# A change to a kernel

A Trainium2 kernel in raw Bass. Each change is traced through the code before it is run; then its result is given, and at the end why.

## The inputs

From the reference program:

~~~python
kernel_name = 'mk_gnn_resnorm_d4_gnn_r16_58fa3b'
~~~

The reference program's inputs, by name, type and shape:

~~~text
x: float32 [6250, 128]
src: int32 [100000]
dst: int32 [100000]
edge_weight: float32 [100000]
L0_gnn_W1: float32 [128, 128]
L0_gnn_b1: float32 [128]
L0_gnn_W2: float32 [128, 128]
L0_gnn_b2: float32 [128]
L0_gnn_W3: float32 [128, 128]
L0_gnn_b3: float32 [128]
L1_gnn_Wl: float32 [128, 128]
L1_gnn_bl: float32 [128]
L1_gnn_Wr: float32 [128, 128]
L1_gnn_br: float32 [128]
L1_gnn_We: float32 [1, 128]
L1_gnn_att: float32 [4, 32]
L1_gnn_bias: float32 [128]
L2_gnn_Wl1: float32 [128, 256]
L2_gnn_bl1: float32 [256]
L2_gnn_Wr1: float32 [128, 256]
L2_gnn_Wl2: float32 [256, 128]
L2_gnn_bl2: float32 [128]
L2_gnn_Wr2: float32 [256, 128]
L3_gnn_W1: float32 [128, 128]
L3_gnn_b1: float32 [128]
L3_gnn_W2: float32 [128, 128]
L3_gnn_b2: float32 [128]
~~~

## The kernel

This version passes the check below. Parts that the changes do not touch are left out, as marked.

~~~python
from contextlib import ExitStack
import concourse.bass as bass
from concourse import mybir
ALU = mybir.AluOpType
ACT = mybir.ActivationFunctionType
AX = mybir.AxisListType
F32 = mybir.dt.float32
I32 = mybir.dt.int32
U32 = mybir.dt.uint32
P = 128
U = 8
RING = 4
EPS = 1e-5
FAR = 1 << 20
def build(nc, x, src, dst, edge_weight, W1, b1, W2, b2, W3, b3, gWl, gbl, gWr, gbr, gWe, gatt, gbias,
          sWl1, sbl1, sWr1, sWl2, sbl2, sWr2, mW1, mb1, mW2, mb2, out):
    N, D = x.shape
    E = src.shape[0]
    H, HC = gatt.shape
    HID = sWl1.shape[1]
    TILES = -(-N // P)
    CHUNKS = -(-E // P)
    VISITS = -(-(CHUNKS + TILES - 1) // (U * RING)) * U * RING
    GROUPS = VISITS // U
    ROUNDS = GROUPS // RING
    VT = -(-VISITS // P)
    COLS = -(-E // (P * 16)) * 16
    EPAD = COLS * P
    CH2 = EPAD // P
    NPAD = TILES * P
    BINS = TILES + 1
    BINS2 = 2 * ROUNDS
    NODES_LAST = N - (TILES - 1) * P
    TW = TILES * P
    assert D == P and CH2 >= CHUNKS and COLS % 16 == 0
    ctx = ExitStack()
    with ctx:
        def sb(name, shape, dt=F32):
            return ctx.enter_context(nc.sbuf_tensor(name, shape, dt))
        def pb(name, shape, dt=F32):
            return ctx.enter_context(nc.psum_tensor(name, shape, dt))
        def sem(name):
            return ctx.enter_context(nc.semaphore(name))
        def dram(name, shape, dt=F32):
            return nc.dram_tensor(name, shape, dt, kind="Internal").ap()
# ... lines 46 to 51 left out
        BIG = 1e30
        BF = mybir.dt.bfloat16
# ... lines 54 to 62 left out
        X = sb("X", [P, TILES, D])
        EXT = H + H + 1
        GW = D + EXT
# ... lines 66 to 68 left out
        Y = big[:, TW:2 * TW].rearrange("p (t f) -> p t f", f=D)
        accG = big[:, 0:TILES * GW]
        ext = big[:, EXT0:EXT0 + VISITS * EXT].rearrange("p (v a) -> p v a", a=EXT)
        Z = sb("Z", [P, TILES, D])
        V = sb("V", [P, TILES, D])
# ... lines 74 to 77 left out
        idxA = sb("idxA", [P, VT * P], I32)
        relA = sb("relA", [P, VT * P])
        idxB = sb("idxB", [P, VT * P], I32)
# ... lines 81 to 86 left out
        TAIL = 3 * 2 * U
        rec_tail = sb("rec_tail", [P, TAIL, 2], I32)
        stage = sb("stage", [P, 6 * U], I32)
        W = sb("W", [P, 15, D])
# ... lines 91 to 129 left out
        s_staged = sem("s_staged")
# ... lines 131 to 134 left out
        s_mm = sem("s_mm")
        s_add = sem("s_add")
        s_tab = sem("s_tab")
# ... lines 138 to 141 left out
        s_scat = [sem("s_scat0"), sem("s_scat1")]
# ... lines 143 to 160 left out
        before, firsts_s = Zf[:, 6 * COLS + P:7 * COLS + P], Zi[0:1, 6 * COLS + P:7 * COLS + P]
# ... lines 162 to 175 left out
        def gsum(h, u):
            return banks[:, 4 * h + u // 3, (u % 3) * GW:(u % 3 + 1) * GW]
        msgf = rows_of[:, :, :, :].rearrange("p j u f -> p (j u f)")
        VP = VT * P
# ... lines 180 to 197 left out
        def pmv(h, n=7):
            return pm[:, h, 0:n * P].rearrange("p (t f) -> p t f", f=P)
        STAGES = [("broadcast A", 1), ("tvA", 1), ("relA", 1), ("idxA", 1), ("weights", 1), ("turn mW", 1)]
        BT = 7
        NB = TILES // BT
# ... lines 203 to 213 left out
        HC_N = -(-TW // 512)
        chunk_of_batch = lambda n: -(-(n + 1) * BT * P // 512) - 1
        HIDDEN = []
# ... lines 217 to 228 left out
        GO = ["halves", "firsts A", "cvA", "tvT A", "rows A", "degrees", "counts", "positions",
              "carry sources", "carries", "largest", "shifted", "self shifted",
              "firsts B", "cvB", "tvT B", "rows B"]
        UP = ["t0", "t1", "t2", "x1", "x_l", "x2", "p", "x3", "h3", "x4"]
        TABLES = ["t0", "t1", "t2", "x_l", "x2", "p", "x3", "h3"]
        def up(name, n=NB - 1):
            return UP.index(name) * NB + n + 1
        def stored(name):
            return (TABLES.index(name) + 1) * NB * 16
        def gathers_before(k):
            return k - (k > 4)
        def segments(cuts):
            at = [0, *sorted(cuts), ROUNDS]
            return list(zip(at, at[1:]))
        def go(name):
            return GO.index(name) + 1
        def tiles_of(engine, first):
            return nc.values_load_multi_w_load_instructions(
                tiles_row[0:1, bass.ds(first, U)], engines=[engine], min_val=0, max_val=TILES - 1,
                skip_runtime_bounds_check_because="t(v) is clipped to the last tile when the list is made")[1]
        @block.sync
        def _(sp):
            def row_layout(to, of, s):
                full = E // COLS
                sp.dma_start(to[0:full, :], of[0:full * COLS].rearrange("(p c) -> p c", c=COLS)).then_inc(s, 16)
                sp.dma_start(to[full:full + 1, 0:E - full * COLS],
                             of[full * COLS:E].rearrange("(p c) -> p c", p=1)).then_inc(s, 16)
# ... lines 256 to 264 left out
            sp.wait_ge(s_list, 48)
            with nc.allow_non_contiguous_dma(reason="the first key of each chunk"):
                sp.dma_start(firsts_i[:, 0:CH2], edge_key[:, 0:1].rearrange("c a -> a c")).then_inc(s_first, 16)
            sp.dma_start(X[:, 0:TILES - 1, :], x[0:(TILES - 1) * P, :].rearrange("(t p) f -> p t f", p=P)).then_inc(s_xin, 16)
# ... lines 269 to 277 left out
            for k, b in enumerate((b1, b2, b3, sbl2, mb1, mb2, gbl, gbr, gbias, gWe.rearrange("a b -> (a b)"), gatt.rearrange("a b -> (a b)"))):
                sp.dma_start(brow[:, k, :], b.rearrange("(a f) -> a f", a=1).to_broadcast([P, D])).then_inc(s_w, 16)
            with nc.allow_non_contiguous_dma(reason="256 numbers, one to a partition"):
                sp.dma_start(bcol[:, :], sbl1.rearrange("(a f) -> f a", a=2)).then_inc(s_w, 16)
            sp.wait_ge(s_go, go("tvT A"))
            for g in range(VT):
                sp.dma_start(tiles_row[0:1, g * P:(g + 1) * P], tvT[g:g + 1, :]).then_inc(s_tv, 16)
            def rows_out(k, n, buf):
                sp.dma_start(tab[k][n * BT * P:(n + 1) * BT * P, :].rearrange("(t p) f -> p t f", p=P),
                             buf[:, n * BT:(n + 1) * BT, :]).then_inc(s_tab, 16)
            def table(name, buf):
                for n in range(NB):
                    sp.wait_ge(s_up, up(name, n))
                    rows_out(TABLES.index(name), n, buf)
            table("t0", Y)
            table("t1", Y)
            table("t2", Y)
            table("x_l", Z)
            with sp.Fori(0, ROUNDS) as i:
                for j in range(RING):
                    sp.wait_ge(s_gath[j], i * (16 * U) + 16 * U * (3 * ROUNDS + 1))
                    sp.dma_start(gathered[bass.ds(i * (RING * P) + j * P, P), :].rearrange("p (u f) -> p u f", u=U), msg[:, j, :, :]).then_inc(s_store[j], 16)
            sp.wait_ge(s_add, U * GROUPS * 4 + 2 * U)
            sp.dma_start(Z[:, :, :], tab[3].rearrange("(t p) f -> p t f", p=P)).then_inc(s_xlback, 16)
            sp.wait_ge(s_go, go("shifted"))
            def read_back(a, z):
                with sp.Fori(a, z) as i:
                    for j in range(RING):
                        sp.wait_ge(s_mm, i * RING + (4 * GROUPS + j + 1))
                        sp.dma_start(msg[:, j, :, :], gathered[bass.ds(i * (RING * P) + j * P, P), :].rearrange("p (u f) -> p u f", u=U)).then_inc(s_back[j], 16)
            read_back(0, ROUNDS // 2)
            sp.dma_start(Z[:, :, :], tab[3].rearrange("(t p) f -> p t f", p=P)).then_inc(s_xlback, 16)
            read_back(ROUNDS // 2, ROUNDS)
            table("x2", X)
            for h in range(2):
                sp.wait_ge(s_scat[h], 16 * U * (COLS // (2 * U)))
            with nc.allow_non_contiguous_dma(reason="the first key of each chunk"):
                sp.dma_start(firsts_i[:, 0:CH2], pairs.rearrange("(c e) a -> c (e a)", e=P)[:, 0:1].rearrange("c a -> a c")).then_inc(s_first, 16)
            table("p", Y)
            sp.wait_ge(s_go, go("tvT B"))
            sp.wait_ge(s_add, U * GROUPS * 7 + 2 * U)
            for g in range(VT):
                sp.dma_start(tiles_row[0:1, g * P:(g + 1) * P], tvT[g:g + 1, :]).then_inc(s_tv, 16)
            table("x3", X)
            table("h3", Y)
            for n in range(NB):
                sp.wait_ge(s_up, up("x4", n))
                full = BT if n < NB - 1 else BT - 1
                sp.dma_start(out[n * BT * P:(n * BT + full) * P, :].rearrange("(t p) f -> p t f", p=P), X[:, n * BT:n * BT + full, :]).then_inc(s_out, 16)
            sp.dma_start(out[(TILES - 1) * P:N, :], X[0:NODES_LAST, TILES - 1, :]).then_inc(s_out, 16)
            sp.wait_ge(s_out, 16 * (NB + 1))
        @block.gpsimd
        def _(pool):
            pool.memset(dst_far, FAR).then_inc(s_const, 1)
            pool.memset(src_far, FAR).then_inc(s_const, 1)
            pool.memset(dst_zero, 0).then_inc(s_const, 1)
            pool.memset(src_zero, 0).then_inc(s_const, 1)
            pool.memset(w_row, 0.0).then_inc(s_const, 1)
            pool.memset(X[:, TILES - 1, :], 0.0).then_inc(s_const, 1)
            pool.memset(ident[:, :], 0.0).then_inc(s_const, 1)
            pool.memset(ones[:, :], 1.0).then_inc(s_const, 1)
            pool.memset(zeros[:, :], 0.0).then_inc(s_const, 1)
            pool.memset(epsb[:, :], EPS).then_inc(s_const, 1)
            pool.iota(iota_i, pattern=[[1, P]], base=0, channel_multiplier=0).then_inc(s_const, 1)
            pool.iota(chunk_no[:, :], pattern=[[1, COLS]], base=0, channel_multiplier=0, allow_small_or_imprecise_dtypes=True).then_inc(s_const, 1)
            pool.iota(vcol_i[:, :], pattern=[[P, VT]], base=0, channel_multiplier=1).then_inc(s_const, 1)
            pool.wait_ge(s_const, 13)
            pool.affine_select(out=ident[:, :], in_=ident[:, :], compare_op=ALU.not_equal, fill=1.0, base=0,
                               pattern=[[-1, P]], channel_multiplier=1).then_inc(s_const, 1)
            pool.affine_select(out=lower[:, :], in_=ones[:, :], compare_op=ALU.is_ge, fill=0.0, base=-1,
                               pattern=[[1, P]], channel_multiplier=-1).then_inc(s_const, 1)
            pool.wait_ge(s_go, go("cvA"))
            for g in range(VT):
                for a, of in enumerate((edge_key, edge_oth, edge_w)):
                    to = rows if a == 2 else rowsi
                    pool.indirect_dma_start(to[:, g, a, :], None, of[:, :],
                                            bass.IndirectOffsetOnAxis(ap=cvi[:, g:g + 1].bitcast(U32), axis=0)).then_inc(s_rows, 16)
            def gather_list_b():
                pool.wait_ge(s_go, go("cvB"))
                for g in range(VT):
                    pool.indirect_dma_start(prow[:, g, :, :].rearrange("p e a -> p (e a)"), None,
                                            pairs.rearrange("(c e) a -> c (e a)", e=P),
                                            bass.IndirectOffsetOnAxis(ap=cvi[:, g:g + 1].bitcast(U32), axis=0)).then_inc(s_rows, 16)
            def scatter(i, b):
                pool.wait_ge(s_scst, i * 2 + (b + 1))
                pool.sem_inc(s_pass, 1)
                for u in range(U):
                    pool.indirect_dma_start(pairs[:, :], bass.IndirectOffsetOnAxis(ap=scat_pos[:, b, u:u + 1].bitcast(U32), axis=0),
                                            scat_rec[:, b, u, :], None).then_inc(s_scat[b], 16)
            def walk(k, cuts={}):
                for a, z in segments(cuts):
                    if a:
                        cuts[a]()
                    with pool.Fori(a, z) as i:
                        for j in range(RING):
                            pool.wait_ge(s_staged, i * RING + (gathers_before(k) * GROUPS + j + 1))
                            pool.sem_inc(s_pass, 1)
                            for u in range(U):
                                pool.indirect_dma_start(msg[:, j, u, :], None, tab[gathers_before(k)][:, :],
                                                        bass.IndirectOffsetOnAxis(ap=stage[:, j * U + u:j * U + u + 1].bitcast(U32), axis=0)).then_inc(s_gath[j], 16)
            for k in range(4):
                walk(k)
            with pool.Fori(0, (COLS - TAIL) // (2 * U)) as i:
                for b in range(2):
                    scatter(i, b)
            pool.wait_ge(s_rectail, 1)
            for c in range(TAIL):
                pool.indirect_dma_start(pairs[:, :], bass.IndirectOffsetOnAxis(ap=posi[:, COLS - TAIL + c:COLS - TAIL + c + 1].bitcast(U32), axis=0),
                                        rec_tail[:, c, :], None).then_inc(s_scat[c // U % 2], 16)
            walk(5, {14: gather_list_b})
            for k in (6, 7, 8):
                walk(k)
        @block.scalar
        def _(act):
            def walk(k, idx):
                act.wait_ge(s_tab, 16 * NB * (gathers_before(k) + 1))
                with act.Fori(0, ROUNDS) as i:
                    for j in range(RING):
                        act.wait_ge(s_mm, i * RING + (k * GROUPS + j + 1))
                        act.copy(stage[:, j * U:(j + 1) * U], idx[:, bass.ds(i * (RING * U) + j * U, U)]).then_inc(s_staged, 1)
            def root(milestone, of, n):
                act.wait_ge(s_go, go(milestone))
                act.activation(of, of, ACT.Sqrt).then_inc(s_root, 1)
            def roots(m):
                for n in range(NB):
                    act.wait_ge(s_mean, m * NB + n + 1)
                    for t in range(n * BT, (n + 1) * BT):
                        last = act.activation(Y[:, t, :], Z[:, t, :], ACT.Square, bias=stat[:, 0, t:t + 1], accum_out=stat[:, 1, t:t + 1])
                    last.then_inc(s_square, 1)
                    act.wait_ge(s_square, m * NB + n + 1)
                    part = stat[:, 1, n * BT:(n + 1) * BT]
                    act.activation(part, part, ACT.Sqrt, bias=epsb[:, :], scale=1.0 / D).then_inc(s_root, 1)
            def rectified(k):
                for n in range(NB):
                    act.wait_ge(s_summed, k * NB + n + 1)
                    act.activation(Y[:, n * BT:(n + 1) * BT, :], Z[:, n * BT:(n + 1) * BT, :], ACT.Relu).then_inc(s_up, 1)
            root("degrees", dinv[:, :], 0)
            walk(0, idxA)
            rectified(0)
            walk(1, idxA)
            rectified(1)
            walk(2, idxA)
            roots(0)
            for n in range(NB):
                b = BATCH["turn X1"] + n
                act.wait_ge(s_pe, b + 1)
                act.copy(Y[:, n * BT:(n + 1) * BT, :], pmv(b % 2)).then_inc(s_ev[b % 2], 1)
            act.wait_ge(s_tab, stored("x_l"))
            with act.Fori(0, ROUNDS) as i:
                for j in range(RING):
                    act.wait_ge(s_add, i * (RING * U) + (U * (3 * GROUPS + j - RING + 1) + 2 * U))
                    act.copy(stage[:, j * U:(j + 1) * U], idxA[:, bass.ds(i * (RING * U) + j * U, U)]).then_inc(s_staged, 1)
                    act.wait_ge(s_oT, i * RING + (j + 1))
                    act.copy(diag[:, j % 2, :, :], pm[:, j % 2, :].rearrange("p (u f) -> p u f", f=P)).then_inc(s_oTc, 1)
            def stage_scatter(i, h, first=False):
                if not first:
                    act.wait_ge(s_scat[h], i * (16 * U))
                cols = slice(h * U, (h + 1) * U) if first else bass.ds(i * (2 * U) + h * U, U)
                act.copy(scat_rec[:, h, :, 0], src_far[:, cols])
                act.copy(scat_rec[:, h, :, 1], dst_zero[:, cols])
                act.copy(scat_pos[:, h, :], posi[:, cols]).then_inc(s_scst, 1)
            def stage_scatters(a, z):
                with act.Fori(a, z) as i:
                    for h in range(2):
                        stage_scatter(i, h)
            act.wait_ge(s_go, go("positions"))
            for j in range(RING):
                act.wait_ge(s_gath[j], 16 * U * 4 * ROUNDS)
            act.copy(rec_tail[:, :, 0], src_far[:, COLS - TAIL:])
            act.copy(rec_tail[:, :, 1], dst_zero[:, COLS - TAIL:]).then_inc(s_rectail, 1)
            for h in range(2):
                stage_scatter(0, h, True)
            stage_scatters(1, 9)
            act.wait_ge(s_go, go("shifted"))
            act.activation(ext[:, :, 0:H], ext[:, :, 0:H], ACT.Exp).then_inc(s_exp, 1)
            stage_scatters(9, 43)
            act.wait_ge(s_go, go("self shifted"))
            act.activation(c12, c12, ACT.Exp).then_inc(s_exp, 1)
            stage_scatters(43, (COLS - TAIL) // (2 * U))
            roots(1)
            for h in range(2):
                act.wait_ge(s_scat[h], 16 * U * (COLS // (2 * U)))
            walk(5, idxA)
            act.wait_ge(s_w, 16 * 23)
            for c in range(HC_N):
                for a in range(2):
                    b = BATCH[f"hidden {c} {a}"]
                    w = min(512, TW - c * 512)
                    act.wait_ge(s_pe, b + 1)
                    act.activation((Vf, Zf)[a][:, c * 512:c * 512 + w], pm[:, b % 2, 0:w], ACT.Relu,
                                   bias=bcol[:, a:a + 1]).then_inc(s_ev[b % 2], 1)
            walk(6, idxA)
            roots(2)
            walk(7, idxB)
            rectified(2)
            walk(8, idxB)
            roots(3)
        @block.tensor
        def _(pe):
            pe.sem_inc(s_mm, RING)
            pe.sem_inc(s_dmm, 2)
            pe.wait_ge(s_const, 15)
            def room(b):
                if b >= 2:
                    pe.wait_ge(s_ev[b % 2], (b - 2) // 2 + 1)
            def turns(stage_name, n, of, ready=None):
                for k in range(-(-n // BT)):
                    b = BATCH[stage_name] + k
                    room(b)
                    if ready:
                        pe.wait_ge(s_up, up(ready, k))
                    for i in range(min(BT, n - k * BT)):
                        m = of(k * BT + i)
                        last = pe.transpose(pm[0:m.shape[1], b % 2, i * P:i * P + m.shape[0]], m, ident[0:m.shape[0], 0:m.shape[0]])
                    last.then_inc(s_pe, 1)
            def broadcast_firsts(name):
                b = BATCH["broadcast " + name]
                pe.wait_ge(s_go, go("firsts " + name))
                room(b)
                pe.matmul(pm[:, b % 2, 0:512], ones[0:1, :], firsts[:, 0:512], start=True, stop=True)
                pe.matmul(pm[:, b % 2, 512:COLS], ones[0:1, :], firsts[:, 512:COLS], start=True, stop=True).then_inc(s_pe, 1)
            def turn_tiles(name):
                pe.wait_ge(s_go, go("cv" + name))
                turns("tv" + name, 1, lambda i: tvc)
            def turn_lists(name):
                pe.wait_ge(s_go, go("rows " + name))
                turns("rel" + name, VT, lambda g: relR[:, g, :])
                turns("idx" + name, VT, lambda g: othR[:, g, :])
                if name == "A":
                    turns("weights", VT, lambda g: rows[:, g, 2, :])
            def degree_step(b, h, sem_value):
                pe.wait_ge(s_doh, sem_value)
                for u in range(U):
                    last = pe.matmul(deg_ps[b], ohl[:, h, :, u], ohh[:, h, :, u], start=False, stop=False, skip_group_check=True)
                last.then_inc(s_dmm, 1)
            def degree_ends(b, first):
                last = pe.matmul(deg_ps[b], zeros[:, :], zeros[:, 0:TILES], start=first, stop=not first, skip_group_check=True)
                if not first:
                    last.then_inc(s_deg, 1)
            broadcast_firsts("A")
            turn_tiles("A")
            degree_ends(0, True)
            with pe.Fori(0, COLS // (2 * U)) as i:
                for h in range(2):
                    degree_step(0, h, i * 2 + (h + 1))
# ... lines 523 to 526 left out
            def walk(k, nodes_first, cuts={}, degrees=False):
                for a, z in segments(cuts):
                    if a:
                        cuts[a]()
                    with pe.Fori(a, z) as i:
                        for j in range(RING):
                            G = i * RING + (k * GROUPS + j)
                            pe.wait_ge(s_oh, i * RING + (k * (GROUPS + 1) + j + 1))
                            pe.wait_ge(s_add, G * U + U)
                            pe.wait_ge(s_gath[j], i * (16 * U) + 16 * U * (gathers_before(k) * ROUNDS + 1))
                            for u in range(U):
                                if nodes_first:
                                    last = pe.matmul(ps[:, j % 2, u, :], oh[:, j % 2, u, :], msg[:, j, u, :], start=True, stop=True)
                                else:
                                    last = pe.matmul(ps[:, j % 2, u, :], msg[:, j, u, :], oh[:, j % 2, u, :], start=True, stop=True)
                            last.then_inc(s_mm, 1)
                            if degrees:
                                degree_step(1, j % 2, i * RING + (COLS // U + j + 1))
            def one_product(b, k, pairs_of):
                room(b)
                for i in range(BT):
                    ab = pairs_of(k * BT + i)
                    for n, (lhsT, rhs) in enumerate(ab):
                        last = pe.matmul(pm[:, b % 2, i * P:(i + 1) * P], lhsT, rhs, start=(n == 0), stop=(n == len(ab) - 1))
                last.then_inc(s_pe, 1)
            def products(stage_name, pairs_of):
                for k in range(NB):
                    one_product(BATCH[stage_name] + k, k, pairs_of)
            def degree_rows():
                for n in range(NB):
                    b = BATCH["rdeg"] + n
                    room(b)
                    pe.wait_ge(s_diag, n + 1)
                    for i in range(BT):
                        last = pe.matmul(pm[:, b % 2, i * P:(i + 1) * P], ones[:, :], diag[:, n % 2, i, :], start=True, stop=True)
                    last.then_inc(s_pe, 1)
            def passed(k):
                pe.wait_ge(s_add, U * GROUPS * (k + 1) + 2 * U)
            def bins():
                b = BATCH["bins"]
                pe.wait_ge(s_go, go("counts"))
                room(b)
                pe.matmul(pm[:, b % 2, 0:BINS2], lower[:, :], cnt, start=True, stop=True)
                pe.matmul(pm[:, b % 2, 512:512 + BINS2], ones[:, :], cnt, start=True, stop=True).then_inc(s_pe, 1)
            for k in range(3):
                turns(f"self {k}", TILES, lambda t: Y[:, t, :], f"t{k}")
                walk(k, False)
                passed(k)
                for n in range(NB):
                    one_product(BATCH[f"gcn {k}"] + n if k < 2 else BATCH[f"gcn 2 batch {n}"], n, lambda t: [(acc[:, t, :], W[:, k, :])])
                if k == 0:
                    bins()
            turns("turn X1", TILES, lambda t: X[:, t, :], "x1")
            for h in range(2):
                pe.wait_ge(s_ev[h], (BATCH["x_l"] + 1 - h) // 2)
            products("x_l", lambda t: [(Y[:, t, :], W[:, 3, :])])
            products("x_r", lambda t: [(Y[:, t, :], W[:, 4, :])])
            for h in range(2):
                pe.wait_ge(s_ev[h], (BATCH["rows of keys"] + 1 - h) // 2)
            with pe.Fori(0, ROUNDS) as i:
                for j in range(RING):
                    G = i * RING + (3 * GROUPS + j)
# ... lines 589 to 593 left out
                    pe.wait_ge(s_oTc, i * RING + (j + 1))
                    pe.wait_ge(s_add, G * U + U)
                    for u, t in enumerate(tiles):
                        last = pe.matmul(ps[:, j % 2, u, :], diag[:, j % 2, u, :], Vf[:, bass.ds(t * P, P)], start=True, stop=True)
                    last.then_inc(s_mm, 1)
            pe.wait_ge(s_add, U * GROUPS * 4 + 2 * U)
            turns("rows of keys", VT, lambda g: relA[:, g * P:(g + 1) * P])
            turns("rows of weights", VT, lambda g: wA[:, g * P:(g + 1) * P])
# ... lines 602 to 615 left out
            with pe.Fori(0, ROUNDS) as i:
                for j in range(RING):
                    G = i * RING + (4 * GROUPS + j)
                    pe.wait_ge(s_oh, i * RING + (4 * (GROUPS + 1) + j + 1))
                    pe.wait_ge(s_add, G * U + U)
                    pe.wait_ge(s_msgs, i * RING + (j + 1))
                    for u in range(U):
                        last = pe.matmul(gsum(j % 2, u), oh[:, j % 2, u, :], rows_of[:, j, u, :], start=True, stop=True)
                    last.then_inc(s_mm, 1)
            passed(4)
            turns("turn X", TILES, lambda t: X[:, t, :], "x2")
# ... lines 627 to 657 left out
        def _(dve):
            n_chain = [0]
            n_go = [0]
            def link(ins):
                n_chain[0] += 1
                ins.then_inc(s_chain, 1)
                dve.wait_ge(s_chain, n_chain[0])
            def reached(name):
                n_go[0] += 1
                assert go(name) == n_go[0], name
                dve.sem_inc(s_go, 1)
            n_up = [0]
            def arose(name, n):
                n_up[0] += 1
                assert up(name, n) == n_up[0], name
                dve.sem_inc(s_up, 1)
            def summed(name, n):
                n_up[0] += 1
                assert up(name, n) == n_up[0], name
                dve.sem_inc(s_summed, 1)
            def wide(a, n=D):
                return a.rearrange("p (t o) -> p t o", o=1).to_broadcast([P, a.shape[1], n])
            def over(a, n=TILES):
                return a.rearrange("p (o f) -> p o f", o=1).to_broadcast([P, n, a.shape[1]])
# ... lines 682 to 687 left out
            def node_halves(node, hi, lo):
                link(dve.tensor_scalar(hi_i, node, 7, None, ALU.logical_shift_right))
                link(dve.tensor_copy(hi_f, hi_i))
                link(dve.tensor_copy(lo_f, node))
                link(dve.scalar_tensor_tensor(out=lo, in0=hi_f, scalar=-128.0, in1=lo_f, op0=ALU.mult, op1=ALU.add))
                link(dve.tensor_scalar(hi, hi_f, float(BINS - 1), None, ALU.min))
            def source_halves():
                link(dve.memset(hi_src, float(BINS2 + 8)))
                link(dve.memset(lo_src, 0.0))
                link(dve.tensor_copy(iota8, iota_f[:, :].rearrange("p (n o) -> p n o", o=1).to_broadcast([P, P, U])))
                node_halves(src_far, hi_src[:, 0:COLS], lo_src[:, 0:COLS])
# ... lines 699 to 701 left out
            def degree_step(hi, lo, first, h, at):
                dve.wait_ge(s_dmm, at)
                cols = lambda a, n: a[:, first].rearrange("p (o u) -> p o u", o=1).to_broadcast([P, n, U])
                dve.tensor_tensor(ohh[:, h, :, :], iota8[:, 0:TILES, :], cols(hi, TILES), ALU.is_equal)
                dve.tensor_tensor(ohl[:, h, :, :], iota8, cols(lo, P), ALU.is_equal).then_inc(s_doh, 1)
            def count_bin(at, col):
                dve.wait_ge(s_bin, at + 1)
                dve.tensor_scalar(mask, hi_src[:, 0:COLS], iota_f[:, col], 0.0, ALU.is_equal, ALU.add,
                                  accum_out=cnt[:, col]).then_inc(s_bin, 1)
            def bin_bases():
                b = BATCH["bins"]
                dve.wait_ge(s_pe, b + 1)
                link(dve.tensor_copy(tot, pm[:, b % 2, 512:512 + BINS2]))
                link(dve.tensor_tensor_scan(run, ones[:, 0:BINS2], tot, 0.0, ALU.mult, ALU.add))
                link(dve.tensor_tensor(run, run, tot, ALU.subtract))
                link(dve.scalar_tensor_tensor(out=base, in0=run, scalar=-1.0, in1=pm[:, b % 2, 0:BINS2], op0=ALU.add, op1=ALU.add))
                dve.sem_inc(s_ev[b % 2], 1)
                link(dve.memset(pos, 0.0))
                link(dve.memset(onesw, 1.0))
            def number_bin(at, col):
                dve.wait_ge(s_bin, at + (BINS2 + 1))
                dve.tensor_scalar(mask, hi_src[:, 0:COLS], iota_f[:, col], None, ALU.is_equal).then_inc(s_bin, 1)
                dve.wait_ge(s_bin, at + (BINS2 + 2))
                dve.tensor_tensor_scan(cum, onesw, mask, base[:, col], ALU.mult, ALU.add).then_inc(s_bin, 1)
                dve.wait_ge(s_bin, at + (BINS2 + 3))
                dve.sem_inc(s_dpass, 1)
                dve.copy_predicated(pos, mask.bitcast(I32), cum).then_inc(s_bin, 1)
            def scale_add(out, sums, scale, add, n):
                for i in range(BT):
                    t = n * BT + i
                    last = dve.scalar_tensor_tensor(out=out[:, t, :], in0=sums[:, i, :], scalar=scale[:, t:t + 1], in1=add(t), op0=ALU.mult, op1=ALU.add)
                link(last)
            def evac(name, n, of, first=0):
                for k in range(first, first + n):
                    b = BATCH[name] + k - first
                    dve.wait_ge(s_pe, b + 1)
                    of(k, pmv(b % 2))
                    dve.sem_inc(s_ev[b % 2], 1)
            def list_firsts(name):
                dve.wait_ge(s_first, 16 if name == "A" else 32)
                link(dve.tensor_scalar(firsts_s, firsts_i, 7, None, ALU.logical_shift_right))
                link(dve.tensor_copy(firsts, firsts_s))
                link(dve.tensor_tensor(firsts, firsts, chunk_no[:, :], ALU.add))
                reached("firsts " + name)
            def list_chunks(name):
                b = BATCH["broadcast " + name]
                dve.wait_ge(s_pe, b + 1)
                for g in range(VT):
                    link(dve.tensor_scalar(before[:, 0:CHUNKS - 1], pm[:, b % 2, 1:CHUNKS], vcol[:, g:g + 1], None, ALU.is_le))
                    link(dve.tensor_reduce(cv[:, g:g + 1], before[:, 0:CHUNKS - 1], AX.X, ALU.add))
                dve.sem_inc(s_ev[b % 2], 1)
                link(dve.tensor_copy(cvi, cv))
                link(dve.tensor_tensor(tv, vcol[:, :], cv, ALU.subtract))
                link(dve.tensor_scalar(tv128, tv, 128.0, None, ALU.mult))
                link(dve.tensor_scalar(tvc, tv, float(TILES - 1), None, ALU.min))
                reached("cv" + name)
            def list_tiles(name):
                evac("tv" + name, 1, lambda k, s: link(dve.tensor_copy(tvT[:, :], s[0:VT, 0, :])))
                reached("tvT " + name)
            def list_rows(name):
                key_rows, oth_rows = (rowsi[:, :, 0, :], rowsi[:, :, 1, :]) if name == "A" else (prow[:, :, :, 0], prow[:, :, :, 1])
                if name == "B":
                    source_halves()
                dve.wait_ge(s_rows, 16 * VT * (3 if name == "A" else 4))
                link(dve.tensor_copy(relR, key_rows))
                link(dve.tensor_copy(othR, oth_rows))
                link(dve.tensor_tensor(relR, relR, wide(tv128, P), ALU.subtract))
                reached("rows " + name)
            def list_columns(name, rel, idx):
                by_visit = lambda a: a[:, :].rearrange("p (g v) -> p g v", g=VT)
                evac("rel" + name, 1, lambda k, s: link(dve.tensor_copy(by_visit(rel), s)))
                evac("idx" + name, 1, lambda k, s: link(dve.tensor_copy(by_visit(idx), s)))
                if name == "A":
                    evac("weights", 1, lambda k, s: link(dve.tensor_copy(by_visit(wA), s)))
            def finish_degrees():
                link(dve.tensor_scalar(dinv[:, :], deg_ps[0], 1.0, None, ALU.add))
                link(dve.tensor_scalar(degin[:, :], deg_ps[0], 1.0, None, ALU.max))
                link(dve.tensor_scalar(hasin[:, :], deg_ps[0], 1.0, None, ALU.min))
                link(dve.reciprocal(degin[:, :], degin[:, :]))
# ... lines 781 to 797 left out
            def onehot(rel, first, j, at):
                dve.wait_ge(s_mm, at)
                dve.tensor_tensor(oh[:, j % 2, :, :], over(iota_f[:, 0:P], U),
                                  rel[:, first].rearrange("p (u o) -> p u o", o=1).to_broadcast([P, U, P]),
                                  ALU.is_equal).then_inc(s_oh, 1)
            def walk(k, rel, cuts={}, extra=None):
                if k:
                    dve.wait_ge(s_oh, k * (GROUPS + 1))
                onehot(rel, slice(0, U), 0, k * GROUPS + RING)
                for a, z in segments(cuts):
                    if a:
                        cuts[a]()
                    with dve.Fori(a, z) as i:
                        for j in range(RING):
                            g8 = i * (RING * U)
                            onehot(rel, bass.ds(g8 + (j + 1) * U, U), j + 1, i * RING + (k * GROUPS + j + RING))
                            if extra:
                                extra(i, j)
                            tiles = tiles_of(mybir.EngineType.DVE, g8 + j * U)
                            dve.wait_ge(s_mm, i * RING + (k * GROUPS + j + 1 + RING))
                            for u, t in enumerate(tiles):
                                dve.wait_ge(s_add, g8 + (U * (k * GROUPS + j) + u + 2 * U))
                                part = accf[:, bass.ds(t * P, P)]
                                dve.tensor_tensor(part, part, ps[:, j % 2, u, :], ALU.add).then_inc(s_add, 1)
                dve.wait_ge(s_add, U * GROUPS * (k + 1) + 2 * U)
            def layer_norm(m, name, rows_of_batch=None):
                tiles = lambda a, n: a[:, n * BT:(n + 1) * BT]
# ... lines 825 to 838 left out
            def batch_of(buf, k):
                return buf[:, k * BT:(k + 1) * BT, :]
# ... lines 841 to 846 left out
            def gcn(k):
                def of(n, s):
                    scale_add(Z, s, dinv2 if k < 2 else dinv, lambda t: Z[:, t, :], n)
                    if k < 2:
                        summed(f"t{k + 1}", n)
                return of
            def counting(i, j):
                if j % 2 == 0:
                    count_bin(i * 2 + j // 2, bass.ds(i * 2 + j // 2, 1))
            def numbering(i, j):
                if j % 2 == 0:
                    number_bin(i * 6 + 3 * (j // 2), bass.ds(i * 2 + j // 2, 1))
            for k in range(3):
# ... lines 860 to 868 left out
                if k == 1:
                    dve.wait_ge(s_bin, 4 * BINS2 + 1)
                    link(dve.tensor_copy(posi[:, :], pos))
                    reached("positions")
                dve.wait_ge(s_tab, 16 * NB * (k + 1))
                if k < 2:
                    evac(f"gcn {k}", NB, gcn(k))
                if k == 0:
                    bin_bases()
            layer_norm(0, "x1", lambda n: evac(f"gcn 2 batch {n}", 1, gcn(2), n))
            def x_l(n, s):
                link(dve.tensor_tensor(batch_of(Z, n), s, over(brow[:, 6, :], BT), ALU.add))
                arose("x_l", n)
            evac("x_l", NB, x_l)
            evac("x_r", NB, lambda n, s: link(dve.tensor_tensor(batch_of(V, n), s, over(brow[:, 7, :], BT), ALU.add)))
            We, att = brow[:, 9, :], brow[:, 10, :]
            dve.wait_ge(s_tab, stored("x_l"))
            dve.wait_ge(s_oh, 3 * (GROUPS + 1))
            onehot(relA, slice(0, U), 0, 3 * GROUPS + RING)
            with dve.Fori(0, ROUNDS) as i:
                for j in range(RING):
                    g8 = i * (RING * U)
                    at = i * (RING * 6) + 6 * j
                    onehot(relA, bass.ds(g8 + (j + 1) * U, U), j + 1, i * RING + (3 * GROUPS + j + RING))
                    dve.wait_ge(s_mm, i * RING + (3 * GROUPS + j + 1 + RING))
                    dve.wait_ge(s_gath[j], i * (16 * U) + 16 * U * (3 * ROUNDS + 1))
                    dve.tensor_tensor(sc_a, ps[:, j % 2, :, :], msg[:, j, :, :], ALU.add).then_inc(s_p1, 1)
                    dve.tensor_tensor(sc_b, over(We, U), wA[:, bass.ds(g8 + j * U, U)].rearrange("p (u o) -> p u o", o=1).to_broadcast([P, U, D]),
# ... lines 897 to 903 left out
                    dve.wait_ge(s_p1, at + 5)
                    dve.tensor_reduce(ext[:, bass.ds(g8 + j * U, U), 0:H], sc_a.rearrange("p u (h c) -> p u h c", h=H), AX.X, ALU.add).then_inc(s_p1, 1)
                    dve.wait_ge(s_p1, at + 6)
                    dve.wait_ge(s_store[j], i * 16 + 16)
                    dve.sem_inc(s_add, U)
            dve.wait_ge(s_add, U * GROUPS * 4 + 2 * U)
            dve.wait_ge(s_xlback, 16)
            link(dve.tensor_tensor(V[:, :, :], V[:, :, :], Z[:, :, :], ALU.add))
            def masks(k, s):
                link(dve.tensor_scalar(tmpR, s, 0.0, None, ALU.is_ge))
                link(dve.scalar_tensor_tensor(out=tmpR, in0=s, scalar=P - 0.5, in1=tmpR, op0=ALU.is_le, op1=ALU.mult))
                link(dve.scalar_tensor_tensor(out=keyR, in0=s, scalar=1.0, in1=tmpR, op0=ALU.add, op1=ALU.mult))
                link(dve.tensor_scalar(keyR, keyR, -1.0, None, ALU.add))
                link(dve.tensor_scalar(tmpR, tmpR, -1.0, BIG, ALU.add, ALU.mult))
# ... lines 918 to 926 left out
            VL = VISITS - (VT - 1) * P
            def scores_rows(h):
                def of(k, s):
                    link(dve.tensor_tensor(A5[:, h, 0:VT - 1, :], s[:, 0:VT - 1, :], tmpR[:, 0:VT - 1, :], ALU.add))
                    link(dve.tensor_tensor(A5[0:VL, h, VT - 1, :], s[0:VL, VT - 1, :], tmpR[0:VL, VT - 1, :], ALU.add))
                return of
# ... lines 933 to 981 left out
                def shift(k, s):
                    m = s.rearrange("p g e -> p (g e)")[:, 0:VISITS]
                    link(dve.tensor_tensor(ext[:, :, H + c], m, lastT[:, 0:VISITS], ALU.mult))
                    if c < H:
                        link(dve.tensor_tensor(ext[:, :, c], ext[:, :, c], m, ALU.subtract))
# ... lines 987 to 992 left out
            def matrices(first, n, j, u0):
                return dve.tensor_tensor(oh[:, j % 2, u0:u0 + n, :], over(iota_f[:, 0:P], n),
                                         relA[:, first].rearrange("p (u o) -> p u o", o=1).to_broadcast([P, n, P]), ALU.is_equal)
            def weigh(first, n, j, u0):
                m = msg[:, j, u0:u0 + n, :].rearrange("p u (h c) -> p u h c", h=H)
                w = ext[:, first, 0:H].rearrange("p u (h o) -> p u h o", o=1).to_broadcast([P, n, H, HC])
                dve.tensor_copy(rows_of[:, j, u0:u0 + n, D:GW], ext[:, first, :])
                return dve.tensor_tensor(m, m, w, ALU.mult)
            for j in range(2):
                dve.wait_ge(s_mm, 4 * GROUPS + RING)
                matrices(slice(j * U, (j + 1) * U), U, j, 0).then_inc(s_oh, 1)
                dve.wait_ge(s_back[j], 16)
                weigh(slice(j * U, (j + 1) * U), U, j, 0).then_inc(s_msgs, 1)
            def sum_round(i, last):
                g8 = i * (RING * U)
                for j in range(RING):
                    more = not (last and j >= RING - 2)
                    tiles = tiles_of(mybir.EngineType.DVE, g8 + j * U)
                    dve.wait_ge(s_mm, i * RING + (4 * GROUPS + j + 1 + RING))
                    if more:
                        dve.wait_ge(s_back[(j + 2) % RING], i * 16 + 16 + 16 * (j >= RING - 2))
                    for u, t in enumerate(tiles):
                        dve.wait_ge(s_add, g8 + (U * (4 * GROUPS + j) + u + 2 * U))
                        part = accG[:, bass.ds(t * GW, GW)]
                        dve.tensor_tensor(part, part, gsum(j % 2, u), ALU.add).then_inc(s_add, 1)
                        if more:
                            u0 = u // 2 * 2
# ... lines 1020 to 1029 left out
            dve.sem_inc(s_oh, 1)
            dve.wait_ge(s_add, U * GROUPS * 5 + 2 * U)
            aG = accG.rearrange("p (t a) -> p t a", a=GW)
            heads = lambda a: a.rearrange("p t (h c) -> p t h c", h=H)
# ... lines 1034 to 1062 left out
            def diagonal(n):
                dve.tensor_tensor(diag[:, n % 2, 0:BT, :], over(ident[:, :], BT), wide(degin[:, n * BT:(n + 1) * BT]), ALU.mult).then_inc(s_diag, 1)
            def degree_rows():
                diagonal(0)
                for n in range(NB):
                    if n + 1 < NB:
                        diagonal(n + 1)
                    b = BATCH["rdeg"] + n
                    dve.wait_ge(s_pe, b + 1)
                    link(dve.tensor_copy(batch_of(Z, n), pmv(b % 2)))
                    dve.sem_inc(s_ev[b % 2], 1)
            def rows_and_tiles_b():
                list_tiles("B")
                list_rows("B")
# ... lines 1077 to 1081 left out
            def p_rows(n, s):
                link(dve.tensor_copy(batch_of(Y, n), s))
                arose("p", n)
# ... lines 1085 to 1089 left out
            def degrees_out(i, j):
                degree_step(hi_src, lo_src, bass.ds(i * (RING * U) + j * U, U), j % 2, i * RING + (COLS // U + j + 1))
            walk(6, relA, extra=degrees_out)
            dve.wait_ge(s_tab, stored("p"))
            layer_norm(2, "x3", lambda n: scale_add(Z, batch_of(acc, n), degin, lambda t: Z[:, t, :], n))
            dve.wait_ge(s_deg, 2)
# ... lines 1096 to 1098 left out
            def mean(k):
                def of(n, s):
                    z = batch_of(Z, n)
                    scale_add(Z, s, degout, lambda t: brow[:, 4 + k, :], n)
                    if k == 0:
                        summed("h3", n)
                    else:
                        link(dve.scalar_tensor_tensor(out=z, in0=z, scalar=0.0, in1=batch_of(X, n), op0=ALU.max, op1=ALU.add))
                return of
# ... lines 1108 to 1111 left out
            walk(8, relB)
            dve.wait_ge(s_tab, stored("h3"))
            layer_norm(3, "x4", lambda n: evac(f"mean 1 batch {n}", 1, mean(1), n))
_INS = ["x", "src", "dst", "edge_weight", "L0_gnn_W1", "L0_gnn_b1", "L0_gnn_W2", "L0_gnn_b2", "L0_gnn_W3", "L0_gnn_b3",
# ... lines 1116 to 1118 left out
def kernel(**inputs):
# ... lines 1120 to 1125 left out
    for name in _INS:
        a = _np.ascontiguousarray(inputs[name])
        arrays[f"in_{name}_dram"] = a
        args.append(nc.dram_tensor(f"in_{name}_dram", a.shape, _mybir.dt.from_np(a.dtype), kind="ExternalInput").ap())
    shape = inputs["x"].shape
    args.append(nc.dram_tensor("out_0_dram", shape, _mybir.dt.float32, kind="ExternalOutput").ap())
# ... lines 1132 to 1135 left out
~~~

## The check

Each version is built for the chip and then run in the instruction-level simulator with its race detector on. The run must end, and the outputs must be finite and agree with the reference within bounds. A version can fail by a data race, a semaphore race, a deadlock, NaN or inf, wrong values, a read of memory that it has not written, or a refusal by the build. The simulator fills memory that was never written with NaN and refuses most reads of bytes that still belong to an earlier tile.

## Change 1, to the kernel above

~~~diff
--- before.py
+++ after.py
@@ -364,19 +364,25 @@
                 for u in range(U):
                     pool.indirect_dma_start(pairs[:, :], bass.IndirectOffsetOnAxis(ap=scat_pos[:, b, u:u + 1].bitcast(U32), axis=0),
                                             scat_rec[:, b, u, :], None).then_inc(s_scat[b], 16)
-            def walk(k, cuts={}):
+            def walk(k, idx, cuts={}):
+                pool.wait_ge(s_tab, 16 * NB * (gathers_before(k) + 1))
                 for a, z in segments(cuts):
                     if a:
                         cuts[a]()
                     with pool.Fori(a, z) as i:
                         for j in range(RING):
+                            if k == 3:
+                                pool.wait_ge(s_add, i * (RING * U) + (U * (3 * GROUPS + j - RING + 1) + 2 * U))
+                            else:
+                                pool.wait_ge(s_mm, i * RING + (k * GROUPS + j + 1))
+                            pool.tensor_copy(stage[:, j * U:(j + 1) * U], idx[:, bass.ds(i * (RING * U) + j * U, U)]).then_inc(s_staged, 1)
                             pool.wait_ge(s_staged, i * RING + (gathers_before(k) * GROUPS + j + 1))
                             pool.sem_inc(s_pass, 1)
                             for u in range(U):
                                 pool.indirect_dma_start(msg[:, j, u, :], None, tab[gathers_before(k)][:, :],
                                                         bass.IndirectOffsetOnAxis(ap=stage[:, j * U + u:j * U + u + 1].bitcast(U32), axis=0)).then_inc(s_gath[j], 16)
             for k in range(4):
-                walk(k)
+                walk(k, idxA)
             with pool.Fori(0, (COLS - TAIL) // (2 * U)) as i:
                 for b in range(2):
                     scatter(i, b)
@@ -384,17 +390,12 @@
             for c in range(TAIL):
                 pool.indirect_dma_start(pairs[:, :], bass.IndirectOffsetOnAxis(ap=posi[:, COLS - TAIL + c:COLS - TAIL + c + 1].bitcast(U32), axis=0),
                                         rec_tail[:, c, :], None).then_inc(s_scat[c // U % 2], 16)
-            walk(5, {14: gather_list_b})
-            for k in (6, 7, 8):
-                walk(k)
+            walk(5, idxA, {14: gather_list_b})
+            walk(6, idxA)
+            for k in (7, 8):
+                walk(k, idxB)
         @block.scalar
         def _(act):
-            def walk(k, idx):
-                act.wait_ge(s_tab, 16 * NB * (gathers_before(k) + 1))
-                with act.Fori(0, ROUNDS) as i:
-                    for j in range(RING):
-                        act.wait_ge(s_mm, i * RING + (k * GROUPS + j + 1))
-                        act.copy(stage[:, j * U:(j + 1) * U], idx[:, bass.ds(i * (RING * U) + j * U, U)]).then_inc(s_staged, 1)
             def root(milestone, of, n):
                 act.wait_ge(s_go, go(milestone))
                 act.activation(of, of, ACT.Sqrt).then_inc(s_root, 1)
@@ -412,21 +413,15 @@
                     act.wait_ge(s_summed, k * NB + n + 1)
                     act.activation(Y[:, n * BT:(n + 1) * BT, :], Z[:, n * BT:(n + 1) * BT, :], ACT.Relu).then_inc(s_up, 1)
             root("degrees", dinv[:, :], 0)
-            walk(0, idxA)
             rectified(0)
-            walk(1, idxA)
             rectified(1)
-            walk(2, idxA)
             roots(0)
             for n in range(NB):
                 b = BATCH["turn X1"] + n
                 act.wait_ge(s_pe, b + 1)
                 act.copy(Y[:, n * BT:(n + 1) * BT, :], pmv(b % 2)).then_inc(s_ev[b % 2], 1)
-            act.wait_ge(s_tab, stored("x_l"))
             with act.Fori(0, ROUNDS) as i:
                 for j in range(RING):
-                    act.wait_ge(s_add, i * (RING * U) + (U * (3 * GROUPS + j - RING + 1) + 2 * U))
-                    act.copy(stage[:, j * U:(j + 1) * U], idxA[:, bass.ds(i * (RING * U) + j * U, U)]).then_inc(s_staged, 1)
                     act.wait_ge(s_oT, i * RING + (j + 1))
                     act.copy(diag[:, j % 2, :, :], pm[:, j % 2, :].rearrange("p (u f) -> p u f", f=P)).then_inc(s_oTc, 1)
             def stage_scatter(i, h, first=False):
@@ -457,7 +452,6 @@
             roots(1)
             for h in range(2):
                 act.wait_ge(s_scat[h], 16 * U * (COLS // (2 * U)))
-            walk(5, idxA)
             act.wait_ge(s_w, 16 * 23)
             for c in range(HC_N):
                 for a in range(2):
@@ -466,11 +460,8 @@
                     act.wait_ge(s_pe, b + 1)
                     act.activation((Vf, Zf)[a][:, c * 512:c * 512 + w], pm[:, b % 2, 0:w], ACT.Relu,
                                    bias=bcol[:, a:a + 1]).then_inc(s_ev[b % 2], 1)
-            walk(6, idxA)
             roots(2)
-            walk(7, idxB)
             rectified(2)
-            walk(8, idxB)
             roots(3)
         @block.tensor
         def _(pe):
~~~

### Trace

**Step 1. Hunks.**
- Pool `walk` gains `idx`, a wait on `s_tab`, a wait on `s_add` (k=3) or `s_mm` (other k), and a `pool.tensor_copy` of `idx` into `stage` that increments `s_staged`.
- Pool calls become `walk(0..3, idxA)`, `walk(5, idxA, {14: gather_list_b})`, `walk(6, idxA)`, `walk(7/8, idxB)`.
- The scalar engine loses its `walk` definition and the calls 0, 1, 2, 5, 6, 7, 8.
- The scalar loop of pass 3 loses `wait_ge(s_tab, stored("x_l"))`, the `s_add` wait and the stage copy; it keeps `s_oT`, the `diag` copy and `s_oTc`.

**Step 2. Is the new Pool instruction legal, and are all names bound?** `stage` and `idxA/idxB` are SBUF and I32, [P, 8] on each side, with no PSUM operand, so Pool may touch both. The values are node indices, below 2^24, so an fp32 path inside the copy keeps them exact. `NB`, `gathers_before` and `idxA` exist in the enclosing scope. The scalar block has no omitted lines, and no call to the deleted `walk` remains in it. `s_staged` is now incremented by Pool alone. No fault here.

**Step 3. Does the gather read `stage` before the copy lands?** The Trainium skill's GPSIMD page warns that consecutive Pool instructions are no barrier between the Q7 cores, and the DMA's descriptors are made by cores that did not write all partitions. The code keeps `pool.wait_ge(s_staged, i * RING + (gathers_before(k) * GROUPS + j + 1))` between them. Counts: walk 0, i=0, j=0 copies, giving 1, and waits for 1. Middle trip i=5, j=2: 23 copies done, waits for 23. Walk 3 starts at 3·GROUPS. Walk 5 has gathers_before 4, and walks 0–3 made exactly 4·GROUPS increments, so its first wait is 4·GROUPS+1. Walk 8 ends at 8·GROUPS. The increment rides on the copy itself, so it means completion. The wait closes the read-after-write.

**Step 4. Can the copy overwrite a slot whose gathers still read it?** Slot j is rewritten every RING=4 groups. PE begins with `sem_inc(s_mm, RING)`. In walk k, trip i, slot j, Pool waits for `i*4 + k*GROUPS + j + 1`, so i*4 + k*GROUPS + j − 3 groups have been multiplied, the newest being the previous user of slot j. PE multiplied it only after `s_gath[j]` reached that trip's full 16·U. For k=0, i=0 the initial 4 meets j=0..3 with nothing outstanding. For i=1, j=0 the wait is 5, which is group 0 multiplied. The last trip follows the same offset. Both `stage` and `msg[:, j]` are therefore free; the DMA write into `msg` follows in Pool order.

**Step 5. Pass 3.** Pool waits `s_add >= i*32 + U*(3*GROUPS + j - 3) + 16`. The 2U offset matches the other `s_add` waits, such as `U * GROUPS * 4 + 2 * U`. At i=0, j=0 this means walk 2 has added all but its last three groups, so slot 0's last group was multiplied and its gathers ended. At i=1, j=0 it means pass 3 group 0 reached `dve.sem_inc(s_add, U)`, which stands after `wait_ge(s_gath[j], ...)`, the `s_p1` waits and `wait_ge(s_store[j], i*16+16)`. The store out of `msg[:, 0]` has ended too. Last trip: group GROUPS−1 waits on group GROUPS−5. No overlap on either buffer.

Walk 5 at i=0, j=0 waits `s_mm >= 5*GROUPS+1`; passes 3 and 4 both increment `s_mm`, so this is reached by walk 4's group GROUPS−4, whose rows had been read back and weighed.

**Step 6. Are `tab` and `idx` written before Pool reads them?** `pool.wait_ge(s_tab, 16*NB*(gathers_before(k)+1))`: walk 0 waits for t0, 3 for x_l, 5 for x2 (index 4), 6 for p, 7 for x3, 8 for h3, in `TABLES` order. Each is a full total, and one table is issued only after its `s_up`. The old scalar walk 0 also followed `go("degrees")`. The t0 rows are said by the names to depend on the rooted `dinv`, whose root waits for that milestone; the exact t0 and `list_columns("A")` call lines are left out, so no more is claimed. For idxB, `tvT B` must be reached before SP issues table x3, and the remaining list B calls are partly left out; walk 7 waits for the same x3 total as before, with `s_mm` as well.

**Step 7. What did the removed scalar waits guard for the work left behind?**
- `rectified(0)`, `rectified(1)` write Y, which the t0/t1 stores read. The vector engine waits `s_tab, 16 * NB * (k + 1)` before `evac(f"gcn {k}")`, and only then `summed`. The scalar engine needs `s_summed`. Covered transitively, as is PE's earlier reading of Y through walk k.
- `roots(0)` squares into Y: the same vector wait, at k=2, precedes `layer_norm(0)`, which gates it through `s_mean` (that increment is in left-out lines).
- `roots(2)` and Y's p rows: `dve.wait_ge(s_tab, stored("p"))` precedes `layer_norm(2)`.
- `roots(3)` and h3: `dve.wait_ge(s_tab, stored("h3"))` precedes `layer_norm(3)`.
- `rectified(2)`: gated by `s_summed` at 2·NB+n+1, after walk 7.

**Step 8. The `diag` writes of pass 3.** The removed `s_add` wait covered only group G−4, yet `diag[:, j % 2]` is reused after two groups. The remaining guard is `wait_ge(s_oT, i*RING + j + 1)`. PE multiplies with `diag` of G−2 before it reaches G's transposes (lines 589–593 are left out, but the `s_oTc` wait after them requires them there). The TensorE page states that matmuls start and complete in program order, so `s_oT` for G means G−2 has been read. At G=0, PE's one-hot comes from a vector instruction issued after `stored("x_l")`, which replaces the removed wait. That holds.

**Step 9. The hidden layer.** Without walk 5, the scalar engine arrives early at `act.wait_ge(s_pe, b + 1)` before writing Vf and Zf. `s_pe` counts batches in PE order, so the write cannot precede its product. Whether every vector read of Z precedes that product lies in lines 627–657, 1077–1081 and 1085–1089, left out; the old walk 5 only waited for `s_mm` short of the final groups, so it never ordered the post-walk scaling by Z either.

**Step 10. Could moving staging onto Pool close a cycle?** Pool order: walks 0–3, scatters, walk 5. The scatters need `s_scst` and `s_rectail` from the scalar engine, whose path no longer contains staging; its `s_gath` wait of 4·ROUNDS trips is met by walk 3, already issued. Walk 5 needs table x2, which SP stores before its `s_scat` waits. At round 14 Pool stops for `cvB`: rounds 0–13 have been staged and gathered, precisely the gathers issued before the cut earlier. Staging ahead was limited by `s_mm` anyway, and the gathers were stopped there. `cvB` needs `firsts_i` B, after scatters already issued. Walk 6 needs p, stored before SP's wait for `s_add` of seven walks. Walk 7 needs x3, after walk 6's sums. No edge returns to a Pool instruction standing later.

**Step 11. Weighing.** The riskiest new access is Pool's rewrite of `stage[:, j]` beside its own queued gathers. `wait_ge(s_mm, i * RING + (k * GROUPS + j + 1))`, or the `s_add` form in pass 3, closes the overwrite, and `s_staged` closes the read. The removed scalar waits are replaced by vector waits visible in the print. What remains uncertain is the left-out code around the hidden layer. The forecast is that the version passes.

Verdict before the run: it passes the check (chance of passing: 87 in 100).

### Result

The version failed with a data race.

~~~text
RaceCondition: Single-core race (core 0)
WRITE(stage) without proper synchronization with prior op READ(stage) that updates s_scat0 to 5776, but this WRITE only waited on s_scat0 >= 5760.
Prior Instruction I-1108 :  PL DMACopy out=[dt.int32@pairs_set:[[2, 100352], [1, 2]]] in=[dt.int32@stage_set+16:[[48, 128], [1, 2]], dt.uint32@stage_set:[[48, 128], [1, 1]], R[Pool_last_index_1106]] queue=qPoolDynamic mode=Copy oob_is_err=True cce_op=AluOpType.bypass single_packet=False ant_dge_precooked=False  update:S[s_scat0]+=16
Current Instruction I-1316 :  PL TensorCopy out=[dt.int32@stage_set:[[48, 128], [1, 8]]] in=[dt.int32@idxA_set:R[Pool_tmp_1321][[896, 128], [1, 8]]]  update:S[s_staged]++1
~~~

## Trying a fix

The message sets a prior scatter DMA, which reads its positions at `stage_set` and its records at `stage_set+16`, against a later Pool copy of `idxA` into `stage`. So `scat_pos` and `scat_rec` lie in `stage`. `scatter` raises `s_scat[0]` by 16·U = 128 a trip; 5760 ends trip i=44 and 5776 is the first DMA of i=45. The 5760 comes from `stage_scatter` at i=45, handed on through `s_scst`. With 784 columns the scatters, tail included, reach 6272 on each semaphore. The scalar engine waited for that before its `walk(5, idxA)`; the change moved staging to Pool without that wait, and neither `s_tab` nor `s_mm` counts scatters. Pool must wait for both totals before walk 5, the only walk that follows scatters. The opposite handover keeps its `s_gath` waits.

~~~diff
--- before.py
+++ after.py
@@ -391,4 +391,6 @@
                 pool.indirect_dma_start(pairs[:, :], bass.IndirectOffsetOnAxis(ap=posi[:, COLS - TAIL + c:COLS - TAIL + c + 1].bitcast(U32), axis=0),
                                         rec_tail[:, c, :], None).then_inc(s_scat[c // U % 2], 16)
+            for h in range(2):
+                pool.wait_ge(s_scat[h], 16 * U * (COLS // (2 * U)))
             walk(5, idxA, {14: gather_list_b})
             walk(6, idxA)
~~~

Each semaphore gets 46 trips of 128 and three tail groups of 128, which is exactly 6272, so both waits can be met by DMAs that Pool has already issued, and no cycle arises. Every scatter read of `stage` then ends before walk 5 writes it. The remaining risk is a second fault in walks 5 to 8 or the hidden layer, where left-out code meets a scalar engine that now runs earlier; walks 0 to 3 ran without a report. Chance of passing: 85 in 100.

The patched version passed the check.

The run confirms that the two waits before walk 5 close the race and that no second fault lay behind it; the patched version was not run on a chip. The patch cures the fault and keeps the whole change. It gives up only overlap of the tail scatters with walk 5, which the passing kernel did not have either. "the only walk that follows scatters" is false: walks 6 to 8 follow them too, and walk 5 is the first.

## Why change 1 failed

The rule is from the Trainium skill's page "DMA: Bandwidth & Descriptors": only the full completion count shows that a DMA is done. In the passing kernel `act.wait_ge(s_scat[h], 16 * U * (COLS // (2 * U)))` preceded the scalar staging. A wait that stands after the tail DMAs must count them too, since their increments could otherwise stand in for those of the loop's scatters. On a chip the hazard is real in principle, but 48 tail DMAs and the x2 work lie between.

The trace in hindsight. Step 4 asked the right question, whether the copy overwrites a slot still being read, but considered only gathers as readers. It named the group four before as "the previous user of slot j"; before walk 5 the previous users are the scatters. Step 5 counted `s_mm >= 5*GROUPS+1` rightly for walk 5, but that count says nothing of the scatters, and step 7 went through the removed waits without the `s_scat` pair that had guarded the deleted `walk(5, idxA)`.

The definitions of `scat_pos` and `scat_rec` are left out, yet the print gives clues. `stage` has `6 * U` columns while staging uses `4 * U`. The scatter positions need 2U columns and the records 4U, which together make 6U. The scalar engine also waits for every `s_gath[j]` before `stage_scatter(0, h, True)`, and for `s_scat` before `walk(5, idxA)`: signs of a shared buffer passing both ways.

Step 10 noted that SP stores x2 "before its `s_scat` waits", which shows that the `s_tab` wait cannot stand in for them. Step 11 repeated the error of step 4: it said that the `s_mm` wait closes the overwrite of `stage`, which does not hold at the start of walk 5. It placed the remaining doubt in the hidden layer, where the patched version's run found no fault.

To carry over. When a producer moves to another engine, the waits placed before its old call must be checked one by one, since they may guard its output buffer against a different reader. A buffer larger than its visible use is a reason to look for a second user.
